# A change to a kernel

A Trainium2 kernel in raw Bass. Each change is traced through the code before it is run; then its result is given, and at the end why.

## The inputs

From the reference program:

~~~python
kernel_name = 'mk_seq_postln_d1_jaxref_r4_6c9aba'
~~~

The reference program's inputs, by name, type and shape:

~~~text
L0_attn_x: float32 [1, 4096, 256]
L0_attn_Wq: float32 [256, 256]
L0_attn_bq: float32 [256]
L0_attn_Wk: float32 [256, 64]
L0_attn_bk: float32 [64]
L0_attn_Wv: float32 [256, 64]
L0_attn_bv: float32 [64]
L0_attn_Wo: float32 [256, 256]
L0_attn_bo: float32 [256]
L0_ffn_W_r: float32 [256, 256]
L0_ffn_W_k: float32 [256, 256]
L0_ffn_W_v: float32 [256, 256]
L0_ffn_mu_r: float32 [256]
L0_ffn_mu_k: float32 [256]
~~~

## The kernel

This version passes the check below. Parts that the changes do not touch are left out, as marked.

~~~python
from contextlib import ExitStack
import concourse.bass as bass
from concourse import mybir
F32 = mybir.dt.float32
BF16 = mybir.dt.bfloat16
ALU = mybir.AluOpType
ACT = mybir.ActivationFunctionType
AX_X = mybir.AxisListType.X
P = 128
HEADS = 16
GROUPS = 4
HPG = HEADS // GROUPS
WINDOW = 128
BLK = 128
SUB = 32
NSUB = BLK // SUB
TILE_KEYS = WINDOW + SUB
SB_BLKS = 4
SB = SB_BLKS * BLK
NTILE = GROUPS * NSUB
TPB = 3
NMAXB = -(-NTILE // TPB)
NSCORE = 2 * GROUPS
PARTS = 3
Q_PART = (0, 0, 0, 1, 1, 2)
K_PART = (0, 1, 2, 0, 1, 0)
NREP = len(Q_PART)
VCOL = 32
MASKED = -1e30
THREE_BANKS = (1, 2, 3)
EPS = 1e-5
def attention_channel_mix(nc, x_nat, x_feat, w_first, w_rest, out):
    S, D = out.shape[1], out.shape[2]
    DH = D // HEADS
    DKV = GROUPS * DH
    DC = D // P
    NBLK = S // BLK
    NSB = S // SB
    QCH = D // P
    NCH = QCH + 1
    ROWS = NREP * DH
    SCALE = float(DH) ** -0.5
    assert 2 * DKV == P and ROWS == 96 and NBLK % SB_BLKS == 0 and NSB % 2 == 0
    N_COLS = NCH + 2 * DC
    MU_COL = NCH
    assert QCH * 2 == HPG and GROUPS * SUB == BLK
    out_blk = out.rearrange("b (t p) d -> (b t) p d", p=BLK)
    q_dram = nc.dram_tensor("q_parts", [2, PARTS, SB_BLKS, QCH, P, BLK], BF16, kind="Internal").ap()
    k_dram = nc.dram_tensor("k_parts", [PARTS, DKV, S], BF16, kind="Internal").ap()
    SPILLS = 16 * PARTS * QCH
    STACKS = 16 * 2 * NREP
    MAX_IN = 16 * HPG
    with ExitStack() as ctx:
        def sb(name, shape, dt=F32):
            return ctx.enter_context(nc.sbuf_tensor(name, shape, dt))
        def bank(name, dt=F32):
            return ctx.enter_context(nc.psum_tensor(name, [P, 512], dt))
        def sem(name):
            return ctx.enter_context(nc.semaphore(name))
        ident = sb("ident", [P, P])
        ident_b = sb("ident_b", [P, P], BF16)
        edge_f = sb("edge_f", [P, 2, SUB])
        edge_mask = sb("edge_mask", [P, TPB, 2, SUB], BF16)
        first_f = sb("first_f", [P, NSUB, TILE_KEYS])
        first_mask = sb("first_mask", [P, NSUB, TILE_KEYS], BF16)
        first = sb("first", [P, N_COLS + DC * NCH * P])
        small_cols = first[:, 0:N_COLS]
        wqkv = first[:, N_COLS:].rearrange("p (c n) -> p c n", c=DC)
        rest_w = sb("rest_w", [P, D + DC * D + 3 * DC * D])
        bo_b = rest_w[:, 0:D]
        wo = rest_w[:, D:D + DC * D].rearrange("p (c n) -> p c n", c=DC)
        w_t = rest_w[:, D + DC * D:].rearrange("p (w c n) -> p w c n", w=3, c=DC)
        minus_half = sb("minus_half", [P, 1])
        warm = sb("warm", [P, 1])
        x_in = sb("x_in", [P, 2, SB_BLKS, D])
        x_bo = sb("x_bo", [P, 2, SB_BLKS, D])
        x_t = sb("x_t", [P, 2, DC, SB])
        proj = sb("proj", [P, NCH, SB])
        rest = sb("rest", [P, NCH, SB])
        parts = sb("parts", [P, NCH, PARTS, SB], BF16)
        qs = sb("qs", [P, 2, SB_BLKS, HPG, GROUPS, BLK], BF16)
        ks = sb("ks", [P, 2, GROUPS, WINDOW + SB], BF16)
        vals = sb("vals", [P, 2, SB_BLKS, GROUPS, VCOL])
        q_tiles = sb("q_tiles", [ROWS, 2, NTILE, HPG * SUB], BF16)
        neg_max = sb("neg_max", [P, NTILE])
        max_rest = sb("max_rest", [P, NTILE])
        max_parts = sb("max_parts", [P, 2, PARTS, NTILE], BF16)
# ... lines 88 to 111 left out
        out_t = sb("out_t", [P, 2, D])
        max_ps = [bank(f"max_ps{i}") for i in range(2)]
        score_ps = [bank(f"score_ps{i}") for i in range(2)]
        av_ps = bank("av_ps")
        gen0 = bank("gen0")
        gen1 = bank("gen1")
        proj_ps = bank("proj_ps")
        s_ident = sem("s_ident")
        s_const = sem("s_const")
# ... lines 121 to 127 left out
        s_proj = sem("s_proj")
        s_pcp = sem("s_pcp")
        s_vtr = sem("s_vtr")
        s_val = sem("s_val")
        s_hi = sem("s_hi")
        s_rest = sem("s_rest")
        s_mid = sem("s_mid")
        s_lo = sem("s_lo")
        s_spill_k = sem("s_spill_k")
        s_spill_q = sem("s_spill_q")
        s_stack = sem("s_stack")
        s_tiles = sem("s_tiles")
# ... lines 140 to 177 left out
        def later(t, n):
            return not isinstance(t, int) or t >= n
        def at(j, par, d):
            return (j + d) % SB_BLKS, par ^ ((j + d) // SB_BLKS & 1)
        def stored(s, j):
            return s * (16 * SB_BLKS // 2) + 16 * ((j - 5) // 2 + 1) + 1
        def loaded(s, par):
            return s * 8 + 16 - 8 * par
        def scored(t, i):
            if isinstance(t, int) and t == 0:
                return i // 2 + 1
            return t * NSCORE - NSCORE // 2 + i + 1
        def max_bank(t, j, i):
            if j in THREE_BANKS and later(t, 1):
                return (max_ps[0], max_ps[1], proj_ps)[i % 3]
            return max_ps[i % 2]
        block = ctx.enter_context(nc.Block())
        def run(eng, start, step, tail=None):
            def superblock(s, par, left=2):
                for j in range(SB_BLKS):
                    step(s, j, par, project=left > 0, coming=left > 1, maxima=left > 0 or j < SB_BLKS - 1,
                         scores=True)
            start()
            superblock(0, 0)
            with eng.Fori(0, (NSB - 4) // 2) as pair:
                superblock(pair * 2 + 1, 1)
                superblock(pair * 2 + 2, 0)
            for left in (2, 1, 0):
                superblock(NSB - 1 - left, (NSB - 1 - left) % 2, left)
            for j in range(SB_BLKS, SB_BLKS + 3):
                step(NSB - 1, j, 1, project=False, coming=False, maxima=False, scores=False)
            if tail:
                tail()
        def behind(t, j, scores, n):
            return later(t, n) and (scores or j - n < SB_BLKS)
        @block.sync
        def _(sp):
            def load_x(s, par):
                if later(s, 2):
                    sp.wait_ge(s_proj, (s - 1) * NCH)
                    sp.nop(nofuse=True)
                sp.dma_start(x_t[:, par], x_feat[s]).then_inc(s_xt[par], 16)
                if later(s, 2):
                    sp.wait_ge(s_xbo, s - 1)
                    sp.nop(nofuse=True)
                sp.dma_start(x_in[:, par], x_nat[s]).then_inc(s_x[par], 16)
            def spill_q(s, par, m):
                sp.wait_ge(s_lo, s * NCH + m + 2)
                sp.nop(nofuse=True)
                for a in range(PARTS):
                    sp.dma_start(q_dram[par, a, :, m].rearrange("j p t -> p j t"),
                                 parts[:, 1 + m, a, :].rearrange("p (j t) -> p j t", t=BLK)).then_inc(s_spill_q, 16)
            def spill_k(s):
                sp.wait_ge(s_lo, s * NCH + 1)
                sp.nop(nofuse=True)
                sp.dma_start(k_dram[:, :, bass.ds(s * SB, SB)].rearrange("a p t -> p a t"),
                             parts[0:DKV, 0]).then_inc(s_spill_k, 16)
            def stack_q(s, par, rep):
                if rep == 0:
                    sp.wait_ge(s_spill_q, s * SPILLS + SPILLS)
                    sp.nop(nofuse=True)
                    if later(s, 2):
                        sp.wait_ge(s_score, scored(s * SB_BLKS - SB_BLKS - 1, NSCORE - 1))
                        sp.nop(nofuse=True)
                sp.dma_start(qs[rep * DH:(rep + 1) * DH, par].rearrange("d j (m x) g t -> d (j m) (x g t)", m=QCH),
                             q_dram[par, Q_PART[rep]].rearrange("j m (d y) t -> d (j m) (y t)", d=DH)
                             ).then_inc(s_stack, 16)
            def stack_k(s, par, rep):
                if rep == 0:
                    sp.wait_ge(s_spill_k, s * 16 + 16)
                    sp.nop(nofuse=True)
                src = k_dram[K_PART[rep]].rearrange("(g d) t -> d g t", d=DH)
                if not later(s, 1):
                    sp.dma_start(ks[rep * DH:(rep + 1) * DH, par, :, WINDOW:], src[:, :, 0:SB]).then_inc(s_stack, 16)
                else:
                    sp.dma_start(ks[rep * DH:(rep + 1) * DH, par],
                                 src[:, :, bass.ds(s * SB - WINDOW, WINDOW + SB)]).then_inc(s_stack, 16)
            def max_in(t, j, par):
                sp.wait_ge(s_maxrow, t + 1)
                sp.nop(nofuse=True)
                for h in range(HPG):
                    sp.dma_start(qs[ROWS:ROWS + PARTS, par, j, h].rearrange("a g t -> a (g t)"),
                                 max_rows[0:PARTS * NTILE, j % 2, h * SUB:(h + 1) * SUB]).then_inc(s_maxin, 16)
            def store(t, buf):
                sp.wait_ge(s_out, t + 1)
                sp.nop(nofuse=True)
                sp.dma_start(out_blk[t], out_t[:, buf]).then_inc(s_store[buf], 16)
            def start():
                load_x(0, 0)
                sp.dma_start(rest_w[:, :], w_rest).then_inc(s_restw, 16)
                load_x(1, 1)
                spill_k(0)
                for m in range(QCH):
                    spill_q(0, 0, m)
                for rep in range(NREP):
                    stack_k(0, 0, rep)
                for rep in range(NREP):
                    stack_q(0, 0, rep)
                max_in(0, 0, 0)
            def step(s, j, par, project, coming, maxima, scores):
                t = s * SB_BLKS + j
                if project and j == 2:
                    for rep in range(3, NREP):
                        stack_k(s + 1, 1 - par, rep)
                    for rep in range(3, NREP):
                        stack_q(s + 1, 1 - par, rep)
                if project and j == 0:
                    spill_k(s + 1)
                if coming and j == 0:
                    load_x(s + 2, par)
                if project and j == 1:
                    spill_q(s + 1, 1 - par, 1)
                if maxima:
                    max_in(t + 1, *at(j, par, 1))
                if project and j == 0:
                    spill_q(s + 1, 1 - par, 0)
                    for rep in range(3):
                        stack_k(s + 1, 1 - par, rep)
                if project and j == 1:
                    for rep in range(3):
                        stack_q(s + 1, 1 - par, rep)
                if behind(t, j, scores, 3):
                    store(t - 3, (j - 3) % 2)
            def tail():
                for buf in range(2):
                    sp.wait_ge(s_store[buf], 16 * (NBLK // 2) + 1)
                    sp.nop(nofuse=True)
            run(sp, start, step, tail)
        @block.gpsimd
        def _(pool):
            def x_plus_bo(s, par):
                if later(s, 2):
                    pool.wait_ge(s_y1, (s - 1) * SB_BLKS)
                pool.wait_ge(s_x[par], loaded(s, par))
                nc.gpsimd.tensor_tensor(x_bo[:, par], x_in[:, par],
                                        bo_b.unsqueeze(1).to_broadcast([P, SB_BLKS, D]), ALU.add).then_inc(s_xbo, 1)
            def rest_of(s, m):
                pool.wait_ge(s_hi, s * NCH + m + 1)
                nc.gpsimd.tensor_tensor(rest[:, m], proj[:, m], parts[:, m, 0], ALU.subtract).then_inc(s_rest, 1)
            def mask(t, i, buf):
                pool.wait_ge(s_exp, scored(t, i))
                pool.nop(nofuse=True)
                v = probs[:, buf, i].rearrange("p (h q) -> p h q", q=BLK)
                sign = 1 if i % 2 else -1
                nc.gpsimd.affine_select(out=v, in_=v, compare_op=ALU.is_ge if i % 2 else ALU.is_gt, fill=0.0,
                                        base=0, pattern=[[0, HPG], [sign, BLK]],
                                        channel_multiplier=-sign).then_inc(s_prob, 1)
            def rstd(u, var, out_, ready, steps, done):
                pool.wait_ge(ready, u * steps + steps)
                nc.gpsimd.tensor_tensor(out_[:, :], var[:, :], minus_half[:, :], ALU.pow).then_inc(done, 1)
            def start():
                nc.gpsimd.memset(minus_half[:, :], -0.5).then_inc(s_const, 1)
                nc.gpsimd.memset(ident[:, :], 0.0).then_inc(s_const, 1)
                nc.gpsimd.memset(edge_f[:, :, :], 0.0).then_inc(s_const, 1)
                nc.gpsimd.memset(first_f[:, :, :], 0.0).then_inc(s_const, 1)
                pool.wait_ge(s_const, 4)
                nc.gpsimd.affine_select(out=ident[:, :], in_=ident[:, :], compare_op=ALU.not_equal, fill=1.0, base=0,
                                        pattern=[[-1, P]], channel_multiplier=1).then_inc(s_ident, 1)
                nc.gpsimd.affine_select(out=first_f[:, :, :], in_=first_f[:, :, :], compare_op=ALU.is_ge, fill=MASKED,
                                        base=-WINDOW, pattern=[[SUB, NSUB], [1, TILE_KEYS]],
                                        channel_multiplier=0).then_inc(s_const, 1)
                pool.wait_ge(s_ident, 1)
                for h in range(HPG):
                    q = slice(h * SUB, (h + 1) * SUB)
                    pool.wait_ge(s_const, 5 + 3 * h)
                    nc.gpsimd.affine_select(out=edge_f[q, 0], in_=edge_f[q, 0], compare_op=ALU.is_gt, fill=MASKED,
                                            base=0, pattern=[[1, SUB]], channel_multiplier=-1).then_inc(s_const, 1)
                    nc.gpsimd.affine_select(out=edge_f[q, 1], in_=edge_f[q, 1], compare_op=ALU.is_ge, fill=MASKED,
                                            base=0, pattern=[[-1, SUB]], channel_multiplier=1).then_inc(s_const, 1)
                    nc.gpsimd.affine_select(out=first_f[q, :, WINDOW:], in_=first_f[q, :, WINDOW:],
                                            compare_op=ALU.is_ge, fill=MASKED, base=0, pattern=[[0, NSUB], [-1, SUB]],
                                            channel_multiplier=1).then_inc(s_const, 1)
                pool.wait_ge(s_const, 5 + 3 * HPG)
                pool.wait_ge(s_restw, 16)
                x_plus_bo(0, 0)
                for m in range(NCH):
                    rest_of(0, m)
                x_plus_bo(1, 1)
                for m in range(NCH):
                    rest_of(1, m)
            def step(s, j, par, project, coming, maxima, scores):
                t = s * SB_BLKS + j
                ahead = project and later(s, 1)
                f2, f3 = (behind(t, j, scores, n) for n in (2, 3))
                u2 = (j - 2) % 2
                def difference():
                    pool.wait_ge(s_x2t, t - 1)
                    if later(t, 3):
                        pool.wait_ge(s_x2p, t - 2)
                    nc.gpsimd.tensor_tensor(diff[:, :, :], x2_t[:, u2, :, 1:], x2_t[:, u2, :, 0:BLK],
                                            ALU.subtract).then_inc(s_diff, 1)
                if f2:
                    rstd(t - 2, var1, rstd1, s_ln1, 3, s_rstd1)
                if ahead and j == 2:
                    x_plus_bo(s + 1, 1 - par)
                if scores:
                    mask(t, 1, j % 2)
                if scores and later(t, 1):
                    mask(t, 2, j % 2)
                if f2:
                    difference()
                if f3:
                    rstd(t - 3, var2, rstd2, s_ln2, 3, s_rstd2)
                if scores and later(t, 1):
                    mask(t, 0, j % 2)
                if coming and j == 3:
                    rest_of(s + 2, 0)
                if scores and later(t, 1):
                    mask(t, 4, j % 2)
                if ahead and j == 0:
                    rest_of(s + 1, 1)
                if scores:
                    mask(t, 3, j % 2)
                if ahead and j == 0:
                    rest_of(s + 1, 2)
                if scores and later(t, 1):
                    mask(t, 6, j % 2)
                if scores:
                    mask(t, 7, j % 2)
                    mask(t, 5, j % 2)
            run(pool, start, step)
        @block.scalar
        def _(act):
            def proj_copy(s, m, ps=None):
                act.wait_ge(s_proj, s * NCH + m + 1)
                if later(s, 1):
                    act.wait_ge(s_lo, s * NCH - NCH + m + 1)
                    if m == 0:
                        act.wait_ge(s_vtr, s)
                nc.scalar.activation(proj[:, m], (ps or proj_ps)[:, 0:SB], ACT.Identity,
                                     bias=small_cols[:, m:m + 1]).then_inc(s_pcp, 1)
            def max_row_copy(t, j):
                act.wait_ge(s_maxtr, t + 1)
                if later(t, 2):
                    act.wait_ge(s_maxin, t * MAX_IN - MAX_IN)
                nc.scalar.copy(max_rows[0:PARTS * NTILE, j % 2],
                               max_ps[0][0:PARTS * NTILE, 0:P // 2].bitcast(BF16)).then_inc(s_maxrow, 1)
            def exps(t, i, buf):
                act.wait_ge(s_score, scored(t, i))
                if i <= 1 and later(t, 2):
                    act.wait_ge(s_av, t - 1)
                nc.scalar.activation(probs[:, buf, i], score_ps[i % 2][:, :], ACT.Exp, scale=SCALE).then_inc(s_exp, 1)
            def start():
                act.dma_start(first[:, :], w_first).then_inc(s_first, 16)
                act.wait_ge(s_const, 1)
                nc.scalar.activation(warm[:, :], minus_half[:, :], ACT.Exp)
                act.wait_ge(s_first, 16)
                for m in range(NCH):
                    proj_copy(0, m, (proj_ps, max_ps[0], max_ps[1])[m])
                for m in range(NCH):
                    proj_copy(1, m)
                max_row_copy(0, 0)
            def step(s, j, par, project, coming, maxima, scores):
                t = s * SB_BLKS + j
                ahead = project and later(s, 1)
                f1, f2 = (behind(t, j, scores, n) for n in (1, 2))
                def att_t_copy():
                    act.wait_ge(s_av, t)
                    nc.scalar.copy(att_t[:, :], av_ps[:, :]).then_inc(s_att_t, 1)
                def x2_t_copy():
                    act.wait_ge(s_x2tr, t - 1)
                    if later(t, 4):
                        act.wait_ge(s_mix, (t - 3) * 4)
                    nc.scalar.copy(x2_t[:, (j - 2) % 2, :, 1:],
                                   gen0[:, 0:DC * BLK].rearrange("p (c q) -> p c q", q=BLK)).then_inc(s_x2t, 1)
                def att_c_copy():
                    act.wait_ge(s_ctr, t)
                    nc.scalar.copy(att_c[:, :, :],
                                   av_ps[:, 0:D].rearrange("p (c q) -> p c q", q=BLK)).then_inc(s_att_c, 1)
                def tanh():
                    act.wait_ge(s_r, t - 1)
                    nc.scalar.activation(tanh_r[:, :], gen1[:, 0:D], ACT.Tanh, scale=0.5).then_inc(s_tanh, 1)
                def relu():
                    act.wait_ge(s_k, t - 1)
                    nc.scalar.activation(relu_k[:, :, :], gen0[:, 0:DC * BLK].rearrange("p (c q) -> p c q", q=BLK),
                                         ACT.Relu).then_inc(s_relu, 1)
                def square():
                    act.wait_ge(s_relu, t - 1)
                    nc.scalar.activation(act_k[:, :, :], relu_k[:, :, :], ACT.Square).then_inc(s_act_k, 1)
                if scores and later(t, 1):
                    exps(t, 0, j % 2)
                if scores:
                    exps(t, 1, j % 2)
                if scores and later(t, 1):
                    exps(t, 2, j % 2)
                if f1:
                    att_t_copy()
                if f2:
                    x2_t_copy()
                if coming and j == 3:
                    proj_copy(s + 2, 0)
                if scores:
                    exps(t, 3, j % 2)
                if scores and later(t, 1):
                    exps(t, 4, j % 2)
                if ahead and j == 0:
                    proj_copy(s + 1, 1)
                if maxima:
                    max_row_copy(t + 1, j + 1)
                if scores:
                    exps(t, 5, j % 2)
                if f1:
                    att_c_copy()
                if f2:
                    tanh()
                if ahead and j == 0:
                    proj_copy(s + 1, 2)
                if scores and later(t, 1):
                    exps(t, 6, j % 2)
                if scores:
                    exps(t, 7, j % 2)
                if f2:
                    relu()
                    square()
            run(act, start, step)
        @block.vector
        def _(dve):
            def hi(s, m):
                dve.wait_ge(s_pcp, s * NCH + m + 1)
                if later(s, 1):
                    if m:
                        dve.wait_ge(s_spill_q, s * SPILLS)
                    else:
                        dve.wait_ge(s_spill_k, s * 16)
                nc.vector.tensor_copy(parts[:, m, 0], proj[:, m]).then_inc(s_hi, 1)
            def mid_lo(s, m):
                dve.wait_ge(s_rest, s * NCH + m + 1)
                nc.vector.tensor_copy(parts[:, m, 1], rest[:, m]).then_inc(s_mid, 1)
                dve.wait_ge(s_mid, s * NCH + m + 1)
                nc.vector.tensor_tensor(parts[:, m, 2], rest[:, m], parts[:, m, 1], ALU.subtract).then_inc(s_lo, 1)
            def val_copy(s, par):
                dve.wait_ge(s_vtr, s + 1)
                if later(s, 2):
                    dve.wait_ge(s_av, s * SB_BLKS - 3)
                nc.vector.tensor_copy(vals[:, par, :, :, 0:DH],
                                      proj_ps[:, 0:SB].rearrange("p (j x g d) -> p j x g d", x=2, g=GROUPS, d=DH)[:, :, 1]
                                      ).then_inc(s_val, 1)
            def tile_q(t, s, j, par):
                if j == 0:
                    dve.wait_ge(s_stack, s * STACKS + STACKS)
                nc.vector.tensor_copy(q_tiles[:, j % 2].rearrange("r n (h q) -> r n h q", q=SUB),
                                      qs[0:ROWS, par, j].rearrange("r h g (n q) -> r (g n) h q", q=SUB)
                                      ).then_inc(s_tiles, 1)
            def tile_max(t, j, i):
                n = min(TPB, NTILE - TPB * i)
                dve.wait_ge(s_maxsc, t * NMAXB + i + 1)
                nc.vector.tensor_reduce(neg_max[:, TPB * i:TPB * i + n],
                                        max_bank(t, j, i)[:, 0:n * TILE_KEYS].rearrange("p (n k) -> p n k", k=TILE_KEYS),
                                        AX_X, ALU.max, negate=True).then_inc(s_max, 1)
            def cut_max(t, j):
                mp = max_parts[:, j % 2]
                dve.wait_ge(s_max, t * NMAXB + NMAXB)
                nc.vector.tensor_copy(mp[:, 0], neg_max[:, :]).then_inc(s_mx, 1)
                dve.wait_ge(s_mx, t * 4 + 1)
                nc.vector.tensor_tensor(max_rest[:, :], neg_max[:, :], mp[:, 0], ALU.subtract).then_inc(s_mx, 1)
                dve.wait_ge(s_mx, t * 4 + 2)
                nc.vector.tensor_copy(mp[:, 1], max_rest[:, :]).then_inc(s_mx, 1)
                dve.wait_ge(s_mx, t * 4 + 3)
                nc.vector.tensor_tensor(mp[:, 2], max_rest[:, :], mp[:, 1], ALU.subtract).then_inc(s_mx, 1)
            def moments(u, y, y_done, stats, mv, var, done):
                dve.wait_ge(y_done, u + 1)
                nc.vector.bn_stats(stats[:, :], y[:, :]).then_inc(done, 1)
                dve.wait_ge(done, u * 3 + 1)
                dve.nop(nofuse=True)
                nc.vector.bn_aggr(mv[:, :], stats[:, :]).then_inc(done, 1)
                dve.wait_ge(done, u * 3 + 2)
                nc.vector.tensor_scalar(var[:, :], mv[:, 1:2], EPS, None, ALU.add).then_inc(done, 1)
            def start():
                nc.vector.memset(ks[ROWS:P], 1.0).then_inc(s_zero, 1)
                nc.vector.memset(ks[0:ROWS, 0, :, 0:WINDOW], 0.0).then_inc(s_zero, 1)
                nc.vector.memset(vals[:, :, :, :, DH:DH + 1], 1.0).then_inc(s_zero, 1)
                nc.vector.memset(vals[:, :, :, :, DH + 1:], 0.0).then_inc(s_zero, 1)
                nc.vector.memset(x2_t[:, 0, :, 0:1], 0.0).then_inc(s_zero, 1)
                for buf in range(2):
                    nc.vector.memset(out_t[:, buf, 0:1], 0.0).then_inc(s_store[buf], 1)
                dve.wait_ge(s_ident, 1)
                nc.vector.tensor_copy(ident_b[:, :], ident[:, :]).then_inc(s_masks, 1)
                for m in range(NCH):
                    hi(0, m)
                    if m:
                        mid_lo(0, m - 1)
                mid_lo(0, NCH - 1)
                val_copy(0, 0)
                dve.wait_ge(s_const, 5 + 3 * HPG)
                for n in range(TPB):
                    nc.vector.tensor_copy(edge_mask[:, n], edge_f[:, :, :]).then_inc(s_masks, 1)
                nc.vector.tensor_copy(first_mask[:, :, :], first_f[:, :, :]).then_inc(s_masks, 1)
                hi(1, 0)
                mid_lo(1, 0)
                hi(1, 1)
                tile_q(0, 0, 0, 0)
                tile_q(1, 0, 1, 0)
                for i in range(NMAXB):
                    tile_max(0, 0, i)
                cut_max(0, 0)
                mid_lo(1, 1)
                hi(1, 2)
                mid_lo(1, 2)
                val_copy(1, 1)
            def step(s, j, par, project, coming, maxima, scores):
                t = s * SB_BLKS + j
                ahead = project and later(s, 1)
                f1, f2, f3 = (behind(t, j, scores, n) for n in (1, 2, 3))
                jv, pv = at(j, par, -1)
                u2, u3 = (j - 2) % 2, (j - 3) % 2
                def mixed(w):
                    dve.wait_ge(s_diff, t - 1)
                    if later(t, 3):
                        dve.wait_ge(s_k if w else s_r, t - 2)
                    for c in range(DC):
                        nc.vector.scalar_tensor_tensor(
                            out=mix[:, w, c], in0=diff[:, c],
                            scalar=small_cols[:, MU_COL + w * DC + c:MU_COL + w * DC + c + 1],
                            in1=x2_t[:, u2, c, 0:BLK], op0=ALU.mult, op1=ALU.add).then_inc(s_mix, 1)
                def first_norm():
                    dve.wait_ge(s_rstd1, t - 1)
                    if later(t, 4):
                        dve.wait_ge(s_x2tr, t - 3)
                    nc.vector.tensor_scalar(x2[:, u2], y1[:, :], mv1[:, 0:1], rstd1[:, 0:1],
                                            ALU.subtract, ALU.mult).then_inc(s_x2, 1)
                def token_before():
                    if later(t, 3):
                        dve.wait_ge(s_x2t, t - 2)
                        nc.vector.tensor_copy(x2_t[:, u2, :, 0:1],
                                              x2_t[:, 1 - u2, :, BLK:BLK + 1]).then_inc(s_x2p, 1)
                def gate():
                    dve.wait_ge(s_v, t - 2)
                    dve.wait_ge(s_tanh, t - 2)
                    nc.vector.scalar_tensor_tensor(out=gated[:, :], in0=tanh_r[:, :], scalar=1.0,
                                                   in1=gen0[:, 0:D], op0=ALU.add, op1=ALU.mult).then_inc(s_gated, 1)
                def second_residual():
                    dve.wait_ge(s_gated, t - 2)
                    nc.vector.scalar_tensor_tensor(out=y2[:, :], in0=gated[:, :], scalar=0.5,
                                                   in1=x2[:, u3], op0=ALU.mult, op1=ALU.add).then_inc(s_y2, 1)
                    moments(t - 3, y2, s_y2, stats2, mv2, var2, s_ln2)
                def normalise():
                    dve.wait_ge(s_atr, t)
                    acc = gen1[:, :].rearrange("p (h g v) -> p h g v", h=HPG, v=VCOL)
                    rc = recip[:, :].rearrange("p (h g v) -> p h g v", h=HPG, v=1)
                    nc.vector.reciprocal(rc, acc[:, :, :, DH:DH + 1]).then_inc(s_recip, 1)
                    dve.wait_ge(s_recip, t)
                    if later(t, 2):
                        dve.wait_ge(s_ctr, t - 1)
                    nc.vector.tensor_tensor(att[:, :].rearrange("p (g h v) -> p h g v", g=GROUPS, v=DH),
                                            acc[:, :, :, 0:DH], rc.to_broadcast([P, HPG, GROUPS, DH]),
                                            ALU.mult).then_inc(s_att, 1)
                def second_norm():
                    dve.wait_ge(s_rstd2, t - 2)
                    if later(t, 5):
                        dve.wait_ge(s_store[u3], stored(s, j))
                    nc.vector.tensor_scalar(out_t[:, u3], y2[:, :], mv2[:, 0:1], rstd2[:, 0:1],
                                            ALU.subtract, ALU.mult).then_inc(s_out, 1)
                def tiles_ahead():
                    jn, pn = at(j, par, 2)
                    tile_q(t + 2, s if j < SB_BLKS - 2 else s + 1, jn, pn)
                def first_residual():
                    dve.wait_ge(s_wo_ps, t)
                    if not later(t, 5):
                        dve.wait_ge(s_xbo, 1)
                    else:
                        dve.wait_ge(s_xbo, s + 1 if j else s)
                    nc.vector.tensor_tensor(y1[:, :], gen1[:, 0:D], x_bo[:, pv, jv], ALU.add).then_inc(s_y1, 1)
                    moments(t - 1, y1, s_y1, stats1, mv1, var1, s_ln1)
                if maxima:
                    tile_max(t + 1, (j + 1) % SB_BLKS, 0)
                    tile_max(t + 1, (j + 1) % SB_BLKS, 1)
                    tile_max(t + 1, (j + 1) % SB_BLKS, 2)
                if f2:
                    token_before()
                if ahead and j == 1:
                    mid_lo(s + 1, 2)
                if f2:
                    first_norm()
                if f3:
                    gate()
                if maxima:
                    tile_max(t + 1, (j + 1) % SB_BLKS, 3)
                if f3:
                    second_residual()
                if maxima:
                    tile_max(t + 1, (j + 1) % SB_BLKS, 4)
                    tile_max(t + 1, (j + 1) % SB_BLKS, 5)
                    cut_max(t + 1, j + 1)
                if f1:
                    normalise()
                if f2:
                    mixed(0)
                    mixed(1)
                if coming and j == 3:
                    hi(s + 2, 0)
                if maxima and (project or j < SB_BLKS - 2):
                    tiles_ahead()
                if ahead and j == 0:
                    hi(s + 1, 1)
                if f3:
                    second_norm()
                if coming and j == 3:
                    mid_lo(s + 2, 0)
                if ahead and j == 0:
                    mid_lo(s + 1, 1)
                if ahead and j == 1:
                    val_copy(s + 1, 1 - par)
                if ahead and j == 0:
                    hi(s + 1, 2)
                if f1:
                    first_residual()
            run(dve, start, step)
        @block.tensor
        def _(pe):
            def project_chunk(s, m, par, ps=None):
                if m == 0:
                    pe.wait_ge(s_xt[par], loaded(s, par))
                    if later(s, 1):
                        pe.wait_ge(s_val, s)
                    if later(s, 2):
                        pe.wait_ge(s_max, (s - 1) * SB_BLKS * NMAXB)
                elif ps is None:
                    pe.wait_ge(s_pcp, s * NCH + m)
                    if m == 1 and later(s, 2):
                        pe.wait_ge(s_max, ((s - 1) * SB_BLKS + 2) * NMAXB)
                for c in range(DC):
                    ins = nc.tensor.matmul((ps or proj_ps)[:, 0:SB], wqkv[:, c, m * P:(m + 1) * P], x_t[:, par, c],
                                           start=(c == 0), stop=(c == DC - 1))
                ins.then_inc(s_proj, 1)
            def v_turn(s):
                pe.wait_ge(s_pcp, s * NCH + NCH)
                if later(s, 2):
                    pe.wait_ge(s_max, ((s - 1) * SB_BLKS + 3) * NMAXB)
                for b in range(SB_BLKS):
                    ins = nc.tensor.transpose(proj_ps[:, b * BLK:(b + 1) * BLK],
                                              proj[:, 0, b * BLK:(b + 1) * BLK], ident[:, :])
                ins.then_inc(s_vtr, 1)
            def max_scores(t, j, par, i, s=0, project=False):
                if i == 0:
                    pe.wait_ge(s_tiles, t + 1)
                    if later(t, 1):
                        pe.wait_ge(s_maxrow, t)
                elif j in THREE_BANKS and later(t, 1):
                    if i == 2:
                        if project and later(s, 1) and j == 1:
                            pe.wait_ge(s_pcp, s * NCH + NCH + 1)
                        elif project and later(s, 1) and j == 2:
                            pe.wait_ge(s_pcp, s * NCH + 2 * NCH)
                        else:
                            pe.wait_ge(s_val, s + 2 if project else s + 1)
                    elif i > 2:
                        pe.wait_ge(s_max, t * NMAXB + i - 2)
                elif i >= 2:
                    pe.wait_ge(s_max, t * NMAXB + i - 1)
                tiles = range(TPB * i, min(TPB * (i + 1), NTILE))
                out_ps = max_bank(t, j, i)[:, 0:len(tiles) * TILE_KEYS]
                if later(t, 1):
                    edges = out_ps.rearrange("p (n e k) -> p n e k", n=len(tiles), k=SUB)[:, :, 0::TILE_KEYS // SUB - 1, :]
                    nc.tensor.matmul(edges, ident_b[:, :], edge_mask[:, 0:len(tiles)], start=True, stop=False,
                                     skip_group_check=True)
                for k, tile in enumerate(tiles):
                    g, n = tile // NSUB, tile % NSUB
                    dst = out_ps[:, k * TILE_KEYS:(k + 1) * TILE_KEYS]
                    if not later(t, 1):
                        nc.tensor.matmul(dst, ident_b[:, :], first_mask[:, n], start=(k == 0), stop=False,
                                         skip_group_check=True)
                    k0 = j * BLK + n * SUB
                    ins = nc.tensor.matmul(dst, q_tiles[:, j % 2, tile],
                                           ks[0:ROWS, par, g, k0:k0 + TILE_KEYS], start=False,
                                           stop=(k == len(tiles) - 1), skip_group_check=True)
                ins.then_inc(s_maxsc, 1)
            def max_turn(t, j):
                pe.wait_ge(s_mx, t * 4 + 4)
                pe.nop(nofuse=True)
                nc.tensor.transpose(max_ps[0][0:PARTS * NTILE, 0:P // 2].bitcast(BF16),
                                    max_parts[:, j % 2].rearrange("p a n -> p (a n)"), ident_b[:, :]).then_inc(s_maxtr, 1)
            def score(t, j, par, i):
                g = i // 2
                if i == 0 or (i == 1 and not later(t, 1)):
                    pe.wait_ge(s_maxin, t * MAX_IN + MAX_IN)
                if later(t, 1):
                    pe.wait_ge(s_exp, scored(t, i) - 2)
                elif i > 1:
                    pe.wait_ge(s_exp, scored(t, i) - 1)
                k0 = j * BLK + (WINDOW if i % 2 else 0)
                nc.tensor.matmul(score_ps[i % 2][:, :].rearrange("p (h q) -> p h q", q=BLK),
                                 ks[0:ROWS + PARTS, par, g, k0:k0 + BLK], qs[0:ROWS + PARTS, par, j, :, g, :],
                                 start=True, stop=True).then_inc(s_score, 1)
            def values(t, j, par):
                pe.wait_ge(s_prob, scored(t, NSCORE - 1))
                if later(t, 1):
                    pe.wait_ge(s_att_c, t)
                halves = (0, 1) if later(t, 1) else (1,)
                for half in halves:
                    jk, pk = at(j, par, half - 1)
# ... lines 768 to 772 left out
            def start():
                pe.wait_ge(s_first, 16)
                for m in range(NCH):
                    project_chunk(0, m, 0, (proj_ps, max_ps[0], max_ps[1])[m])
                pe.wait_ge(s_ident, 1)
                v_turn(0)
# ... lines 779 to 788 left out
                pe.wait_ge(s_restw, 16)
            def step(s, j, par, project, coming, maxima, scores):
                t = s * SB_BLKS + j
                ahead = project and later(s, 1)
                f1, f2, f3 = (behind(t, j, scores, n) for n in (1, 2, 3))
                jn, pn = at(j, par, 1)
                jv, pv = at(j, par, -1)
                u2 = (j - 2) % 2
                def second_product():
                    pe.wait_ge(s_act_k, t - 2)
                    for c in range(DC):
                        ins = nc.tensor.matmul(gen0[:, 0:D], act_k[:, c], w_t[:, 2, c], start=(c == 0),
                                               stop=(c == DC - 1))
                    ins.then_inc(s_v, 1)
                def turn_x2():
                    pe.wait_ge(s_x2, t - 1)
                    if f3:
                        pe.wait_ge(s_gated, t - 2)
                    for c in range(DC):
                        ins = nc.tensor.transpose(gen0[:, c * BLK:(c + 1) * BLK], x2[:, u2, c * P:(c + 1) * P],
                                                  ident[:, :])
                    ins.then_inc(s_x2tr, 1)
                def turn_back():
                    pe.wait_ge(s_att_t, t)
                    if later(t, 2):
                        pe.wait_ge(s_y1, t - 1)
                    for h in range(HPG):
                        ins = nc.tensor.transpose(gen1[:, h * P:(h + 1) * P], att_t[:, h * BLK:(h + 1) * BLK],
                                                  ident[:, :])
                    ins.then_inc(s_atr, 1)
                def turn_attention():
                    pe.wait_ge(s_att, t)
                    for c in range(DC):
                        ins = nc.tensor.transpose(av_ps[:, c * BLK:(c + 1) * BLK], att[:, c * P:(c + 1) * P],
                                                  ident[:, :])
                    ins.then_inc(s_ctr, 1)
                def r_product():
                    pe.wait_ge(s_mix, (t - 2) * 4 + 2)
                    if f1:
                        pe.wait_ge(s_att, t)
                    else:
                        pe.wait_ge(s_y1, t - 1)
                    for c in range(DC):
                        ins = nc.tensor.matmul(gen1[:, 0:D], mix[:, 0, c], w_t[:, 0, c], start=(c == 0),
                                               stop=(c == DC - 1))
                    ins.then_inc(s_r, 1)
                def k_product():
                    pe.wait_ge(s_mix, (t - 2) * 4 + 4)
                    pe.wait_ge(s_x2t, t - 1)
                    for o in range(DC):
                        for c in range(DC):
                            ins = nc.tensor.matmul(gen0[:, o * BLK:(o + 1) * BLK], w_t[:, 1, c, o * P:(o + 1) * P],
                                                   mix[:, 1, c], start=(c == 0), stop=(c == DC - 1))
                    ins.then_inc(s_k, 1)
                def output_product():
                    pe.wait_ge(s_att_c, t)
                    if f2:
                        pe.wait_ge(s_tanh, t - 1)
                    for c in range(DC):
                        ins = nc.tensor.matmul(gen1[:, 0:D], att_c[:, c], wo[:, c], start=(c == 0),
                                               stop=(c == DC - 1))
                    ins.then_inc(s_wo_ps, 1)
# ... lines 851 to 904 left out
def _columns(a, n):
    return a.reshape(n, P).T
def kernel(**inputs):
# ... lines 908 to 910 left out
    def given(name):
        return np.asarray(inputs[name])
    x = given("L0_attn_x")
    B, S, D = x.shape
    DH = D // HEADS
    NSB, DC = B * S // SB, D // P
    x_nat = x.reshape(NSB, SB_BLKS, P, D).transpose(0, 2, 1, 3)
    x_feat = x.reshape(NSB, SB, DC, P).transpose(0, 3, 2, 1)
    def by_lane(a):
        return a.reshape(a.shape[:-1] + (GROUPS, 2, 2, DH)).swapaxes(-4, -3).swapaxes(-3, -1).reshape(a.shape)
# ... lines 921 to 931 left out
    for name, a in (("x_nat", x_nat), ("x_feat", x_feat), ("w_first", w_first), ("w_rest", w_rest)):
        arrays[name] = np.ascontiguousarray(a)
        args.append(nc.dram_tensor(name, a.shape, mybir.dt.from_np(a.dtype), kind="ExternalInput").ap())
    args.append(nc.dram_tensor("out_0", x.shape, F32, kind="ExternalOutput").ap())
# ... lines 936 to 939 left out
~~~

## The check

Each version is built for the chip and then run in the instruction-level simulator with its race detector on. The run must end, and the outputs must be finite and agree with the reference within bounds. A version can fail by a data race, a semaphore race, a deadlock, NaN or inf, wrong values, a read of memory that it has not written, or a refusal by the build. The simulator fills memory that was never written with NaN and refuses most reads of bytes that still belong to an earlier tile.

## Change 1, to the kernel above

~~~diff
--- before.py
+++ after.py
@@ -75,7 +75,7 @@
         x_in = sb("x_in", [P, 2, SB_BLKS, D])
         x_bo = sb("x_bo", [P, 2, SB_BLKS, D])
         x_t = sb("x_t", [P, 2, DC, SB])
-        proj = sb("proj", [P, NCH, SB])
+        kv_proj = sb("kv_proj", [P, SB])
         rest = sb("rest", [P, NCH, SB])
         parts = sb("parts", [P, NCH, PARTS, SB], BF16)
         qs = sb("qs", [P, 2, SB_BLKS, HPG, GROUPS, BLK], BF16)
@@ -311,9 +311,9 @@
                 pool.wait_ge(s_x[par], loaded(s, par))
                 nc.gpsimd.tensor_tensor(x_bo[:, par], x_in[:, par],
                                         bo_b.unsqueeze(1).to_broadcast([P, SB_BLKS, D]), ALU.add).then_inc(s_xbo, 1)
-            def rest_of(s, m):
-                pool.wait_ge(s_hi, s * NCH + m + 1)
-                nc.gpsimd.tensor_tensor(rest[:, m], proj[:, m], parts[:, m, 0], ALU.subtract).then_inc(s_rest, 1)
+            def low_part(s, m):
+                pool.wait_ge(s_mid, s * NCH + m + 1)
+                nc.gpsimd.tensor_tensor(parts[:, m, 2], rest[:, m], parts[:, m, 1], ALU.subtract).then_inc(s_lo, 1)
             def mask(t, i, buf):
                 pool.wait_ge(s_exp, scored(t, i))
                 pool.nop(nofuse=True)
@@ -351,10 +351,10 @@
                 pool.wait_ge(s_restw, 16)
                 x_plus_bo(0, 0)
                 for m in range(NCH):
-                    rest_of(0, m)
+                    low_part(0, m)
                 x_plus_bo(1, 1)
                 for m in range(NCH):
-                    rest_of(1, m)
+                    low_part(1, m)
             def step(s, j, par, project, coming, maxima, scores):
                 t = s * SB_BLKS + j
                 ahead = project and later(s, 1)
@@ -381,15 +381,15 @@
                 if scores and later(t, 1):
                     mask(t, 0, j % 2)
                 if coming and j == 3:
-                    rest_of(s + 2, 0)
+                    low_part(s + 2, 0)
                 if scores and later(t, 1):
                     mask(t, 4, j % 2)
                 if ahead and j == 0:
-                    rest_of(s + 1, 1)
+                    low_part(s + 1, 1)
                 if scores:
                     mask(t, 3, j % 2)
                 if ahead and j == 0:
-                    rest_of(s + 1, 2)
+                    low_part(s + 1, 2)
                 if scores and later(t, 1):
                     mask(t, 6, j % 2)
                 if scores:
@@ -398,14 +398,23 @@
             run(pool, start, step)
         @block.scalar
         def _(act):
-            def proj_copy(s, m, ps=None):
+            def high_part(s, m, ps=None):
                 act.wait_ge(s_proj, s * NCH + m + 1)
                 if later(s, 1):
-                    act.wait_ge(s_lo, s * NCH - NCH + m + 1)
-                    if m == 0:
+                    if m:
+                        act.wait_ge(s_spill_q, s * SPILLS)
+                    else:
+                        act.wait_ge(s_spill_k, s * 16)
+                nc.scalar.activation(parts[:, m, 0], (ps or proj_ps)[:, 0:SB], ACT.Identity,
+                                     bias=small_cols[:, m:m + 1]).then_inc(s_hi, 1)
+                if m == 0:
+                    if later(s, 1):
                         act.wait_ge(s_vtr, s)
-                nc.scalar.activation(proj[:, m], (ps or proj_ps)[:, 0:SB], ACT.Identity,
-                                     bias=small_cols[:, m:m + 1]).then_inc(s_pcp, 1)
+                    nc.scalar.activation(kv_proj[:, :], (ps or proj_ps)[:, 0:SB], ACT.Identity,
+                                         bias=small_cols[:, 0:1]).then_inc(s_pcp, 1)
+            def middle_part(s, m):
+                act.wait_ge(s_rest, s * NCH + m + 1)
+                nc.scalar.copy(parts[:, m, 1], rest[:, m]).then_inc(s_mid, 1)
             def max_row_copy(t, j):
                 act.wait_ge(s_maxtr, t + 1)
                 if later(t, 2):
@@ -423,10 +432,17 @@
                 nc.scalar.activation(warm[:, :], minus_half[:, :], ACT.Exp)
                 act.wait_ge(s_first, 16)
                 for m in range(NCH):
-                    proj_copy(0, m, (proj_ps, max_ps[0], max_ps[1])[m])
-                for m in range(NCH):
-                    proj_copy(1, m)
+                    high_part(0, m, (proj_ps, max_ps[0], max_ps[1])[m])
+                    if m:
+                        middle_part(0, m - 1)
+                middle_part(0, NCH - 1)
+                high_part(1, 0)
+                middle_part(1, 0)
+                high_part(1, 1)
+                middle_part(1, 1)
+                high_part(1, 2)
                 max_row_copy(0, 0)
+                middle_part(1, 2)
             def step(s, j, par, project, coming, maxima, scores):
                 t = s * SB_BLKS + j
                 ahead = project and later(s, 1)
@@ -465,13 +481,13 @@
                 if f2:
                     x2_t_copy()
                 if coming and j == 3:
-                    proj_copy(s + 2, 0)
+                    high_part(s + 2, 0)
                 if scores:
                     exps(t, 3, j % 2)
                 if scores and later(t, 1):
                     exps(t, 4, j % 2)
                 if ahead and j == 0:
-                    proj_copy(s + 1, 1)
+                    high_part(s + 1, 1)
                 if maxima:
                     max_row_copy(t + 1, j + 1)
                 if scores:
@@ -481,30 +497,29 @@
                 if f2:
                     tanh()
                 if ahead and j == 0:
-                    proj_copy(s + 1, 2)
+                    middle_part(s + 1, 1)
+                    high_part(s + 1, 2)
                 if scores and later(t, 1):
                     exps(t, 6, j % 2)
+                if coming and j == 3:
+                    middle_part(s + 2, 0)
                 if scores:
                     exps(t, 7, j % 2)
+                if ahead and j == 0:
+                    middle_part(s + 1, 2)
                 if f2:
                     relu()
                     square()
             run(act, start, step)
         @block.vector
         def _(dve):
-            def hi(s, m):
-                dve.wait_ge(s_pcp, s * NCH + m + 1)
+            def rest_part(s, m, ps=None):
+                dve.wait_ge(s_hi, s * NCH + m + 1)
                 if later(s, 1):
-                    if m:
-                        dve.wait_ge(s_spill_q, s * SPILLS)
-                    else:
-                        dve.wait_ge(s_spill_k, s * 16)
-                nc.vector.tensor_copy(parts[:, m, 0], proj[:, m]).then_inc(s_hi, 1)
-            def mid_lo(s, m):
-                dve.wait_ge(s_rest, s * NCH + m + 1)
-                nc.vector.tensor_copy(parts[:, m, 1], rest[:, m]).then_inc(s_mid, 1)
-                dve.wait_ge(s_mid, s * NCH + m + 1)
-                nc.vector.tensor_tensor(parts[:, m, 2], rest[:, m], parts[:, m, 1], ALU.subtract).then_inc(s_lo, 1)
+                    dve.wait_ge(s_lo, s * NCH - NCH + m + 1)
+                nc.vector.scalar_tensor_tensor(out=rest[:, m], in0=(ps or proj_ps)[:, 0:SB],
+                                               scalar=small_cols[:, m:m + 1], in1=parts[:, m, 0],
+                                               op0=ALU.add, op1=ALU.subtract).then_inc(s_rest, 1)
             def val_copy(s, par):
                 dve.wait_ge(s_vtr, s + 1)
                 if later(s, 2):
@@ -553,26 +568,19 @@
                 dve.wait_ge(s_ident, 1)
                 nc.vector.tensor_copy(ident_b[:, :], ident[:, :]).then_inc(s_masks, 1)
                 for m in range(NCH):
-                    hi(0, m)
-                    if m:
-                        mid_lo(0, m - 1)
-                mid_lo(0, NCH - 1)
+                    rest_part(0, m, (proj_ps, max_ps[0], max_ps[1])[m])
                 val_copy(0, 0)
                 dve.wait_ge(s_const, 5 + 3 * HPG)
                 for n in range(TPB):
                     nc.vector.tensor_copy(edge_mask[:, n], edge_f[:, :, :]).then_inc(s_masks, 1)
                 nc.vector.tensor_copy(first_mask[:, :, :], first_f[:, :, :]).then_inc(s_masks, 1)
-                hi(1, 0)
-                mid_lo(1, 0)
-                hi(1, 1)
+                for m in range(NCH):
+                    rest_part(1, m)
                 tile_q(0, 0, 0, 0)
                 tile_q(1, 0, 1, 0)
                 for i in range(NMAXB):
                     tile_max(0, 0, i)
                 cut_max(0, 0)
-                mid_lo(1, 1)
-                hi(1, 2)
-                mid_lo(1, 2)
                 val_copy(1, 1)
             def step(s, j, par, project, coming, maxima, scores):
                 t = s * SB_BLKS + j
@@ -644,8 +652,6 @@
                     tile_max(t + 1, (j + 1) % SB_BLKS, 2)
                 if f2:
                     token_before()
-                if ahead and j == 1:
-                    mid_lo(s + 1, 2)
                 if f2:
                     first_norm()
                 if f3:
@@ -664,21 +670,17 @@
                     mixed(0)
                     mixed(1)
                 if coming and j == 3:
-                    hi(s + 2, 0)
+                    rest_part(s + 2, 0)
                 if maxima and (project or j < SB_BLKS - 2):
                     tiles_ahead()
                 if ahead and j == 0:
-                    hi(s + 1, 1)
+                    rest_part(s + 1, 1)
                 if f3:
                     second_norm()
-                if coming and j == 3:
-                    mid_lo(s + 2, 0)
-                if ahead and j == 0:
-                    mid_lo(s + 1, 1)
                 if ahead and j == 1:
                     val_copy(s + 1, 1 - par)
                 if ahead and j == 0:
-                    hi(s + 1, 2)
+                    rest_part(s + 1, 2)
                 if f1:
                     first_residual()
             run(dve, start, step)
@@ -692,7 +694,9 @@
                     if later(s, 2):
                         pe.wait_ge(s_max, (s - 1) * SB_BLKS * NMAXB)
                 elif ps is None:
-                    pe.wait_ge(s_pcp, s * NCH + m)
+                    pe.wait_ge(s_rest, s * NCH + m)
+                    if m == 1:
+                        pe.wait_ge(s_pcp, s + 1)
                     if m == 1 and later(s, 2):
                         pe.wait_ge(s_max, ((s - 1) * SB_BLKS + 2) * NMAXB)
                 for c in range(DC):
@@ -700,12 +704,13 @@
                                            start=(c == 0), stop=(c == DC - 1))
                 ins.then_inc(s_proj, 1)
             def v_turn(s):
-                pe.wait_ge(s_pcp, s * NCH + NCH)
+                pe.wait_ge(s_pcp, s + 1)
+                pe.wait_ge(s_rest, s * NCH + (NCH if later(s, 1) else 1))
                 if later(s, 2):
                     pe.wait_ge(s_max, ((s - 1) * SB_BLKS + 3) * NMAXB)
                 for b in range(SB_BLKS):
                     ins = nc.tensor.transpose(proj_ps[:, b * BLK:(b + 1) * BLK],
-                                              proj[:, 0, b * BLK:(b + 1) * BLK], ident[:, :])
+                                              kv_proj[:, b * BLK:(b + 1) * BLK], ident[:, :])
                 ins.then_inc(s_vtr, 1)
             def max_scores(t, j, par, i, s=0, project=False):
                 if i == 0:
@@ -715,9 +720,10 @@
                 elif j in THREE_BANKS and later(t, 1):
                     if i == 2:
                         if project and later(s, 1) and j == 1:
-                            pe.wait_ge(s_pcp, s * NCH + NCH + 1)
+                            pe.wait_ge(s_rest, s * NCH + NCH + 1)
+                            pe.wait_ge(s_pcp, s + 2)
                         elif project and later(s, 1) and j == 2:
-                            pe.wait_ge(s_pcp, s * NCH + 2 * NCH)
+                            pe.wait_ge(s_rest, s * NCH + 2 * NCH)
                         else:
                             pe.wait_ge(s_val, s + 2 if project else s + 1)
                     elif i > 2:
~~~

### Trace

1. The diff in order.
   - `proj` [P,NCH,SB] becomes `kv_proj` [P,SB].
   - Pool: `rest_of` becomes `low_part`, waiting on `s_mid`, writing `parts[:, m, 2]` and raising `s_lo`. The call sites keep their places.
   - ACT: `proj_copy` becomes `high_part`, which writes `parts[:, m, 0]` (`s_hi`) and, for m == 0, `kv_proj` (`s_pcp`). `middle_part` writes `parts[:, m, 1]` (`s_mid`). Start and step are reordered.
   - DVE: `hi`/`mid_lo` become `rest_part`, which reads PSUM, the bias column and the high part, writes `rest`, and raises `s_rest`.
   - DVE start runs all three `rest_part(1, m)` before the tiles.
   - PE: `project_chunk`, `v_turn` and `max_scores` wait on `s_rest` and the rescaled `s_pcp`.

2. Space and operands. `proj` held 3·512·4 = 6144 bytes per partition and `kv_proj` holds 2048, so space shrinks. `scalar_tensor_tensor` has one PSUM tensor (`proj_ps`), a bf16 SBUF `in1`, an fp32 [P,1] scalar and an SBUF output. The Trainium skill's PSUM page permits one PSUM tensor input on VectorE. `low_part` touches only SBUF, as Pool requires. ACT writes bf16 to SBUF, not PSUM. These operands are legal.

3. Values. The high part is bf16(ps + bias), rest is (ps + bias) − high, middle is bf16(rest), and low is rest − middle. These are the same three parts as before. `kv_proj` holds fp32 ps + bias for chunk 0, the only chunk `v_turn` read. The bias column was loaded before ACT passed `s_first`, and DVE follows through `s_hi`. No value changes beyond rounding.

4. Do the `s_pcp` counts match? There is now one increment per superblock. `v_turn(0)` waits for 1 and `v_turn(1)` for 2. `project_chunk(1,1)` waits `s_pcp >= 2` and `s_rest >= 4`. For middle superblock s = 4, chunk (5,1) waits `s_pcp >= 6`, `s_rest >= 16`. `max_scores` at j == 1 waits `s*3+4 = 16` and `s+2 = 6`, so chunk (5,0) has been read by both engines. At j == 2 it waits for 18, all three chunks. These agree.

5. Can `parts` be overwritten during a spill? `high_part(s,1)` waits `s_spill_q >= s*SPILLS`, and `high_part(s,0)` waits `s_spill_k >= s*16`. ACT's `middle_part` follows those waits, and Pool's `low_part` follows `s_mid`. A spill waits on `s_lo`, which follows `s_mid`, `s_rest` and `s_hi`, so all three parts are complete when it reads. Closed.

6. `rest` and `kv_proj` reuse. `rest_part(s,m)` waits `s_lo >= (s-1)*3+m+1`; that increment follows both the Pool read and, through `s_mid`, the ACT read. `kv_proj` is rewritten after `s_vtr >= s`, when the transposes of s−1 are complete.

7. Start, superblock 0. Chunks go to `proj_ps`, `max_ps[0]`, `max_ps[1]`. ACT runs high 0, high 1, middle 0, high 2, middle 1, middle 2; DVE runs rest 0, 1, 2. Middle 0 needs rest 0, which needs high 0, so there is no cycle. Could `v_turn(0)` overwrite `proj_ps` early? It waits `s_pcp >= 1` and `s_rest >= 1`, which cover both readers. `max_scores(0)` waits `s_tiles >= 1`, after all `rest_part` calls on DVE, so the borrowed banks are free.

8. Start, superblock 1. DVE now needs `s_hi >= 6` before `tile_max(0,0,*)`. That needs `project_chunk(1,2)`, which waits `s_rest >= 5`. PE start is partly left out, so its place before the first block's maxima cannot be read. ACT `high_part(1,1)` needs only the spills of superblock 0. No printed line closes a cycle.

9. Steady state at j == 0. ACT reaches `middle_part(s+1,1)` after `tanh`, which needs `r_product` and so `mixed(0)` on DVE. `rest_part(s+1,1)` follows `mixed` and `tiles_ahead`. `project_chunk(s+1,2)` now waits for that DVE work instead of an ACT copy. Could this lock? Chunk 1 already waits for `(s*4+2)*6` maxima, so it follows all max scores of that step. The place of chunk 2 against `turn_back` and `turn_x2` is left out (step). No cycle is shown.

10. Pool at j == 0 waits for `s_mid` before `mask(t, 3)`. ACT before that middle part needs exps 0 to 5, `att_c_copy` and `tanh`, none of which needs mask 3. `low_part(s+1,2)` waits for a middle part after `exps(t, 7)`, and `score(t, 7)` waits only on `s_exp`. At j == 3, `middle_part(s+2,0)` needs `rest_part(s+2,0)`, after `mixed`; ACT has by then passed `tanh`. These close.

11. The m == 0 reads of `proj_ps`. ACT runs the activation into `parts[:, 0, 0]` with `.then_inc(s_hi, 1)`, and then a second activation: `nc.scalar.activation(kv_proj[:, :], (ps or proj_ps)[:, 0:SB], ...)` with `.then_inc(s_pcp, 1)`. DVE's `rest_part` waits `s_hi >= s*NCH + m + 1` and reads `(ps or proj_ps)[:, 0:SB]`. Is the second ACT read ordered against this DVE read? `rest_part` has no wait on `s_pcp`, and the ACT read has no wait on `s_rest`. For s = 0, DVE starts at `s_hi` = 1 while ACT has no wait between its two activations. Both stream 512 columns over 128 partitions of one bank, each for hundreds of nanoseconds.

12. Does read against read matter? The Trainium skill's PSUM page states that ScalarE and VectorE on one bank × quadrant together raise `PSUM_COLLISION`, reads against reads included, and that colliding readers mostly get wrong data. PE waits for both readers but does not separate them. For s ≥ 1 the `s_vtr` and `s_lo` waits are usually already met, so the pair meets again at each superblock.

13. Is the removed arrangement different? Formerly ACT alone read a projection chunk from PSUM, and DVE read `proj` in SBUF. Other printed pairs, such as `tile_max` with `max_row_copy` and `tanh` with `first_residual`, are separated by waits (`s_mx`/`s_maxtr`/`s_maxrow`, `s_tanh`/`s_wo_ps`). The unordered pair is therefore new. For m = 1 and 2, `s_hi` follows the only ACT read, so those are clean.

14. Weighing. Buffer reuse, counts and values close. Deadlock rests only on unseen PE positions. The remaining fault is the unordered ACT and DVE access to the `proj_ps` bank for chunk 0, met first in the start with overlap practically certain. The forecast is a PSUM bank conflict reported as a race; the doubt is whether the detector counts two reads.

Verdict before the run: it fails with a data race (chance of passing: 39 in 100).

### Result

The version failed with a data race.

~~~text
PsumBankConflict: PSUM bank conflict (core 0): DVE READ(proj_ps) and the earlier Activation READ(proj_ps) both use PSUM bank 7, partitions 0-31, and nothing orders them: the earlier instruction is Activation instruction #4 and engine DVE is only synchronized with Activation instructions through #3.
Prior Instruction I-1740 : ACT Activation out=[dt.float32@kv_proj_set:[[512, 128], [1, 512]]] in=[dt.float32@proj_ps_set:[[512, 128], [1, 512]], dt.float32@first_set:[[775, 128], [1, 1]], 1, 0] func=ActivationFunctionType.Identity  update:S[s_pcp]++1
Current Instruction I-2903 : DVE TensorScalarPtr wait:S[s_hi]>=1 out=[dt.float32@rest_set:[[1536, 128], [1, 512]]] in=[dt.float32@proj_ps_set:[[512, 128], [1, 512]], dt.float32@first_set:[[775, 128], [1, 1]], dt.bfloat16@parts_set:[[4608, 128], [1, 512]]] op0=AluOpType.add reverse0=False op1=AluOpType.subtract reverse1=False apply_transpose=False is_tensor_scalar_addr=False is_scalar_tensor_tensor=True is_tensor_tensor_scan=False negate_second_output=False  update:S[s_rest]++1
~~~

## Trying a fix

Step 11 found this: DVE's `rest_part` passes `s_hi`>=1 while Activation's `kv_proj` copy, instruction #4, also reads `proj_ps` (bank 7); DVE is ordered only through #3. For m == 0, `rest_part` must also wait for `s_pcp` at s + 1. No other chunk has two ACT reads.

~~~diff
--- before.py
+++ after.py
@@ -516,4 +516,6 @@
             def rest_part(s, m, ps=None):
                 dve.wait_ge(s_hi, s * NCH + m + 1)
+                if m == 0:
+                    dve.wait_ge(s_pcp, s + 1)
                 if later(s, 1):
                     dve.wait_ge(s_lo, s * NCH - NCH + m + 1)
~~~

`s_pcp` rises once per superblock, on the second ACT read, so s + 1 orders DVE behind both reads in every superblock. That read waits only for `s_vtr` >= s, and `val_copy` for s - 1 already precedes this `rest_part` on DVE, so no cycle is added. The remaining risk is a deadlock hidden by this stop: all `rest_part(1, m)` calls precede the first maxima, and the matching PE lines are left out. Chance of passing: 77 in 100.

The patched version deadlocked.

~~~text
DeadlockException: Deadlock detected!
simulate(): machine quiescent with 41 timeline(s) still parked — deadlock:
  core 0 I-1764: parked on SemWait { wait: SyncWait { sync_type: semaphore, id: 111, ant_name: Some("s_proj"), wait_mode: sem_ge_imm, wait_value: Some(6), wait_reg: None }, receive_overhead_ns: 4 }
  core 0 I-2924: parked on SemWait { wait: SyncWait { sync_type: semaphore, id: 115, ant_name: Some("s_hi"), wait_mode: sem_ge_imm, wait_value: Some(6), wait_reg: None }, receive_overhead_ns: 11 }
  core 0 I-4895: parked on DeviceAcquire { device: Engine { engine: PE, component: WAIT_STAGE }, role: OTHER, parts: DeviceParts { mask: 65535, mode: 0 } }
  core 0 I-4895: parked on SemWait { wait: SyncWait { sync_type: semaphore, id: 122, ant_name: Some("s_tiles"), wait_mode: sem_ge_imm, wait_value: Some(1), wait_reg: None }, receive_overhead_ns: 29 }
[cut]
~~~

### A second try, on top of the first

The first fault is gone; a deadlock it hid now shows. The message is cut. Activation's `high_part(1, 2)` waits for `s_proj` 6, the third chunk of superblock 1. PE's first `max_scores` waits for `s_tiles` 1, so that chunk likely follows it. DVE waits for `s_hi` 6 in `rest_part(1, 2)`, which change 1 placed before `tile_q(0, 0, 0, 0)`: the ring closes. Formerly `hi(1, 2)` followed `cut_max(0, 0)`. The repair can let the tiles and block 0's maxima run before DVE needs that chunk. Only `rest_part(1, 2)` moves, to after `cut_max(0, 0)`: a place before it would fail should PE turn the maxima before projecting. `rest_part(1, 1)` stays, since the chunk needs `s_rest` 5.

~~~diff
--- before.py
+++ after.py
@@ -577,5 +577,5 @@
                     nc.vector.tensor_copy(edge_mask[:, n], edge_f[:, :, :]).then_inc(s_masks, 1)
                 nc.vector.tensor_copy(first_mask[:, :, :], first_f[:, :, :]).then_inc(s_masks, 1)
-                for m in range(NCH):
+                for m in range(NCH - 1):
                     rest_part(1, m)
                 tile_q(0, 0, 0, 0)
@@ -584,4 +584,5 @@
                     tile_max(0, 0, i)
                 cut_max(0, 0)
+                rest_part(1, NCH - 1)
                 val_copy(1, 1)
             def step(s, j, par, project, coming, maxima, scores):
~~~

DVE reaches `tile_q` with `s_hi` at 5, PE leaves `s_tiles`, and block 0's first maxima no longer need the third chunk. `s_rest` still rises in chunk order, and `val_copy(1, 1)` still follows the last rest. Two risks rest on left-out lines: `v_turn(1)`, which waits for `s_rest` 6, might stand before the last maxima scores, and a steady step might place chunk 2 before `turn_back`. Both seem less likely than a pass. Chance of passing: 77 in 100.

The patched version passed the check.

The run confirms that the added `s_pcp` wait and the later `rest_part(1, NCH - 1)` pass together; the patched version was not run on a chip. It cures both faults and keeps the change. DVE's first chunk read no longer overlaps Activation's copy into `kv_proj`, and the third rest no longer precedes the first tiles. PE's order was a guess at left-out lines, supported by the deadlock, and the exact place after `cut_max(0, 0)` was not tested against others.

## Why change 1 failed

The deciding rule is in the message and in the Trainium skill's PSUM page: ScalarE and VectorE may not use one bank and quadrant together, two reads included. Before the change only ACT read the projection chunk from PSUM, and DVE took `proj` from SBUF after `s_pcp`.

The second fault falls under a rule of order: an engine must not wait for a result whose producer stands, on another engine, behind work that this engine has yet to release.

A chip would be harmed if the reads overlap: the page reports a collision error and mostly wrong data for colliding readers. How often they overlap in this kernel is not run.

The trace in hindsight. The forecast was right, by the right cause. Step 11 decided it, and step 12 supplied the read-against-read rule. The result settles the doubt in step 14: the detector does report two reads. Step 12 went too far in saying that the pair meets again at each superblock: nothing orders the two reads there, but the printed lines do not show that they overlap each time.

Step 8 left open where `project_chunk(1,2)` stands against the first maxima. Once the conflict was mended, the run after the first try showed the deadlock there, so the change held two faults and the first hid the second. Step 8 was also wrong that `high_part(1,1)` needs only the spills: it waits for `s_proj` 5 too, a wait that ACT had passed when it parked at 6. In the patched version the first maxima no longer depend on that chunk. Step 9 also rested on left-out PE lines; the patched version passed with its steady-state order unchanged.

To carry over. When a change lets a second engine read a PSUM bank directly, check that waits order its read, in one direction or the other, against every read by the first engine of the same bank and quadrant, and not just against the instruction that made its other operand; ScalarE and VectorE reads need this too. When it also moves waits earlier in an engine's program, check that no awaited result stands behind work which that engine still has to release.
